# Two mixture-of-experts passes around a soft-capped attention block on 4096 tokens

A Trainium2 kernel in raw Bass, and a series of changes to it. Each change is traced through the code, then its result is given.

The kernel runs a shared-expert and routed-expert layer over eight chunks of 512 tokens, then attention over sixteen blocks of 256, then a second expert layer. Python generators under `Flow` decide at build time in which order instructions are put on the five queues `P`, `A`, `V`, `G` and `S`. Each `do` or `dma` returns a tag of semaphore, value and modelled time, and later instructions wait on those tags. Many SBUF buffers and the eight PSUM banks are handed out by `Slots` pools, whose releases carry the tags of the last users. Matmuls in F32R use high and low halves, many of them made by `split`, and routed rows travel through the DRAM tensors `slots0` and `slots1` by indirect scatters from `G`.

## The inputs

The reference program's inputs, by name, type and shape:

~~~text
L0_attn_X: float32 [16, 256, 256]
L0_attn_Wq: float32 [256, 512]
L0_attn_Wk: float32 [256, 256]
L0_attn_Wv: float32 [256, 256]
L0_attn_Wo: float32 [512, 256]
L0_ffn_w_norm: float32 [256]
L0_ffn_w_router: float32 [256, 32]
L0_ffn_w_gate: float32 [32, 256, 176]
L0_ffn_w_up: float32 [32, 256, 176]
L0_ffn_w_down: float32 [32, 176, 256]
L0_ffn_sw_gate: float32 [256, 704]
L0_ffn_sw_up: float32 [256, 704]
L0_ffn_sw_down: float32 [704, 256]
L0_ffn_w_shared_gate: float32 [256, 1]
~~~

## The kernel

This version passes the check below. Parts that the changes do not touch are left out, as marked.

~~~python
from contextlib import ExitStack
import concourse.bass as bass
from concourse import mybir
F32 = mybir.dt.float32
F32R = mybir.dt.float32r
BF16 = mybir.dt.bfloat16
I32 = mybir.dt.int32
ALU = mybir.AluOpType
ACTF = mybir.ActivationFunctionType
AX = mybir.AxisListType
def latest(tags):
    if tags is None:
        return 0.0
    if isinstance(tags, list):
        return max([latest(t) for t in tags], default=0.0)
    return tags[2]
class Queue:
    def __init__(self, e, sem):
        self.e, self.sem, self.n, self.seen, self.at = e, sem, 0, {}, 0.0
    def wait(self, *tags):
        for t in tags:
            if t is None:
                continue
            if isinstance(t, list):
                self.wait(*t)
                continue
            sem, val, _ = t
            if self.seen.get(sem.name, 0) < val:
                self.seen[sem.name] = val
                self.e.wait_ge(sem, val)
    def do(self, ns, fn, *tags):
        self.wait(*tags)
        self.n += 1
        fn(self.e).then_inc(self.sem, 1)
        self.at = max(self.at, latest(list(tags))) + ns
        return (self.sem, self.n, self.at + 130)
    def quiet(self, ns, fn, *tags):
        self.wait(*tags)
        fn(self.e)
        self.at = max(self.at, latest(list(tags))) + ns
    def dma(self, ns, fn, slot, *tags, hold=60):
        self.wait(*tags)
        slot[1] += 16
        fn(self.e).then_inc(slot[0], 16)
        self.at = max(self.at, latest(list(tags))) + hold
        return (slot[0], slot[1], self.at + ns)
class Flow:
    def __init__(self):
        self.todo, self.seq, self.now, self.ranks = [], 0, 0.0, {}
    def push(self, at, g, val=None):
        self.seq += 1
        self.todo.append((max(at, self.now), self.seq, g, val))
    def spawn(self, g, queue=None, rank=0):
        self.ranks[g] = (queue, rank)
        self.push(self.now, g)
    def order(self, step):
        at, seq, g, _ = step
        queue, rank = self.ranks[g]
        return (max(at, queue.at) if queue else at, rank, seq)
    def run(self):
        while self.todo:
            step = min(self.todo, key=self.order)
            self.todo.remove(step)
            at, _, g, val = step
            self.now = max(self.now, at)
            try:
                want = g.send(val)
            except StopIteration:
                continue
            if isinstance(want, Event):
                if want.fired:
                    self.push(latest(want.tags), g, want.tags)
                else:
                    want.waiting.append(g)
            elif isinstance(want, tuple) and isinstance(want[0], Slots):
                want[0].ask(g, *want[1:])
            else:
                self.push(latest(want), g)
class Event:
    def __init__(self, flow):
        self.flow, self.fired, self.tags, self.waiting = flow, False, [], []
    def fire(self, *tags):
        self.fired, self.tags = True, list(tags)
        for g in self.waiting:
            self.flow.push(latest(self.tags), g, self.tags)
        self.waiting = []
class Slots:
    def __init__(self, flow, bufs, free=None):
        self.flow, self.bufs, self.waiting = flow, list(bufs), []
        self.idle = [(i, b, free) for i, b in enumerate(self.bufs)]
    def ask(self, g, n, first=False):
        self.waiting.insert(0 if first else len(self.waiting), (g, n))
        self.serve()
    def serve(self):
        while self.waiting and self.waiting[0][1] <= len(self.idle):
            g, n = self.waiting.pop(0)
            self.idle.sort(key=lambda s: latest(s[2]))
            got, self.idle = self.idle[:n], self.idle[n:]
            self.flow.push(latest([s[2] for s in got]), g, got[0] if n == 1 else got)
    def release(self, i, *tags):
        self.idle.append((i, self.bufs[i], list(tags)))
        self.serve()
def ns_act(n, ap=0):
    return 70 + 0.833 * n + 93 * ap
def ns_dve(n, ap=0):
    return 68 + 1.042 * n + 61 * ap
def ns_fast(n, ap=0):
    return 68 + 0.521 * n + 61 * ap
def program(nc, x_in, wq, wk, wv, wo, w_norm, w_router, w_gate, w_up, w_down, s_gate, s_up, s_down,
            w_sg, cosd, sind, out):
    T, C, E, F, FS, CAP = 4096, 256, 32, 176, 704, 128
    NC, NB, R = 8, 16, 289
    PAD, GONE, FLOOR = -1.0e30, -3.0e38, -87.33655
    LATE = ((6, 7), (5, 6, 7))
    bufd = [nc.dram_tensor(f"slots{f}", [E * CAP, R], F32, kind="Internal").ap() for f in range(2)]
    acc0 = nc.dram_tensor("acc0", [T + 128, C], F32, kind="Internal").ap()
    accd = [acc0, out]
    def rows(d, c):
        return d[c * 512:(c + 1) * 512, :].rearrange("(i p) c -> p i c", p=128)
    ctx = ExitStack()
    with ctx:
        flow = Flow()
        def sb(name, shape, dt=F32, c=ctx):
            return c.enter_context(nc.sbuf_tensor(name, shape, dt))
        def sem(name):
            return ctx.enter_context(nc.semaphore(name))
        def event():
            return Event(flow)
        def events():
            return [[event() for _ in range(NC)] for _ in range(2)]
        def pool(bufs, free=None):
            return Slots(flow, bufs, free)
        P, A, V, G, S = (Queue(e, sem(n)) for e, n in ((nc.tensor, "s_pe"), (nc.scalar, "s_act"), (nc.vector, "s_dve"),
                                                        (nc.gpsimd, "s_pool"), (nc.sync, "s_sp")))
        def slot(name):
            return [sem(name), 0]
        ident = sb("ident", [128, 128])
        tri = sb("tri", [128, 128], BF16)
        onesb = sb("onesb", [128, 128], BF16)
        ones32 = sb("ones32", [128, 32])
        wn = sb("wn", [128, 2])
        eb = sb("eb", [128, 4, 32])
        tokid = sb("tokid", [128, 33], I32)
        cst = sb("cst", [128, 256])
        snt = sb("snt", [128, 256])
        wrg = sb("wrg", [128, 2, 33])
        sguh = sb("sguh", [128, 2, 1408], F32R)
        sgul = sb("sgul", [128, 2, 1408], F32R)
        swdh = sb("swdh", [128, 6, 256], F32R)
        swdl = sb("swdl", [128, 6, 256], F32R)
        wah = sb("wah", [128, 2, 1024], F32R)
        wal = sb("wal", [128, 2, 1024], F32R)
        woh = sb("woh", [128, 4, 256], F32R)
        wol = sb("wol", [128, 4, 256], F32R)
        XB = pool([sb(f"xb{i}", [128, 4, 256]) for i in range(4)])
        XNE = pool([sb(f"xne{i}", [128, 4, R]) for i in range(2)])
        XT = pool([(sb(f"xth{i}", [128, 2, 512], F32R), sb(f"xtl{i}", [128, 2, 512], F32R)) for i in range(3)])
        H = pool([(sb(f"hh{i}", [128, 512], F32R), sb(f"hl{i}", [128, 512], F32R)) for i in range(3)])
        XW = pool([sb(f"xw{i}", [128, 512]) for i in range(2)])
        TMP = pool([sb(f"tmp{i}", [128, 512]) for i in range(5)])
        def norm_set(i):
            return tuple(sb(f"n{n}{i}", sh, dt) for n, sh, dt in (("st", [128, 4, 6], F32), ("mv", [128, 4, 2], F32), ("a", [128, 8], F32),
                                                                  ("y", [128, 8], F32), ("t", [128, 8], F32), ("h", [128, 8], F32),
                                                                  ("i", [128, 8], I32), ("c", [128, 2, 4], F32)))
        NORM = pool([norm_set(i) for i in range(2)])
        ROUTE = pool([tuple(sb(f"r{n}{i}", sh, dt) for n, sh, dt in (
            ("dd", [128, 4, 36], F32), ("pr", [128, 4, 32], F32), ("mr", [128, 4, 36], F32), ("t1", [128, 4, 32], F32),
            ("k1", [128, 4, 32], F32), ("m8", [128, 4, 8], F32), ("mx", [128, 4], F32), ("den", [128, 8], F32), ("gn", [128, 4], F32),
            ("msk", [128, 4, 32], BF16))) for i in range(1)])
        RUN = [[sb(f"run{f}{i}", [128, 32], BF16) for i in range(2)] for f in range(2)]
        IX = pool([sb(f"ix{i}", [128, 4, 4], I32) for i in range(2)])
        SG = [[sb(f"sg{f}_{c}", [128, 8]) for c in range(NC)] for f in range(2)]
        BANK = pool([ctx.enter_context(nc.psum_tensor(f"ps{i}", [128, 512], F32)) for i in range(8)])
        d_x = [slot(f"d_x{i}") for i in range(4)]
        d_base = [slot(f"d_base{i}") for i in range(4)]
        d_scat = [slot(f"d_scat{i}") for i in range(2)]
        d_w = [slot(f"d_w{i}") for i in range(12)]
        d_raw = [slot(f"d_raw{i}") for i in range(2)]
        d_row = [slot(f"d_row{i}") for i in range(6)]
        d_y = slot("d_y")
        d_fill = [slot(f"d_fill{i}") for i in range(3)]
        d_x1 = [slot(f"d_x1{i}") for i in range(4)]
        chain = {"tag": None}
        t_wn = S.dma(2500, lambda e: e.dma_start(wn[:, :], w_norm.rearrange("(k p) -> p k", p=128), allow_slow_non_contiguous=True),
                     d_w[0])
        t_wr = [S.dma(2500, lambda e: e.dma_start(wrg[:, :, 0:32], w_router.rearrange("(k p) e -> p k e", p=128)), d_w[1]),
                S.dma(2500, lambda e: e.dma_start(wrg[:, :, 32:33], w_sg.rearrange("(k p) e -> p k e", p=128),
                                                  allow_slow_non_contiguous=True), d_w[2])]
        t = G.do(150, lambda e: e.memset(ident[:, :], 1.0))
# ... lines 190 to 199 left out
        def rsqrt(scr, n, *tags):
# ... lines 201 to 214 left out
            return t
        def stats(scr, xs, t_src, fr):
            st, mv = scr[0:2]
            t_st = []
            for i in range(len(t_src)):
                yield t_src[i]
                t_st.append(V.do(ns_dve(256), lambda e: e.bn_stats(st[:, i, :], xs[:, i, :]), t_src[i], fr))
            yield t_st
            return [V.do(75, lambda e: e.bn_aggr(mv[:, i, :], st[:, i, :]), t_st[i], fr) for i in range(len(t_src))]
        def split(eng, n, hi, lo, raw, *tags, low=None):
            if eng is V:
                th = V.do(ns_fast(n), lambda e: e.tensor_copy(hi, raw), *tags)
            elif eng is G:
                th = G.do(137 + 0.88 * n, lambda e: e.tensor_scalar(hi, raw, 1.0, 0.0, ALU.mult, ALU.add), *tags)
            else:
                th = A.do(ns_act(n), lambda e: e.activation(hi, raw, ACTF.Copy), *tags)
            yield th
            if low is G:
                tl = G.do(137 + 2.13 * n, lambda e: e.tensor_tensor(lo, raw, hi.bitcast(F32), ALU.subtract), th, *tags)
            else:
                tl = V.do(ns_dve(n), lambda e: e.tensor_tensor(lo, raw, hi.bitcast(F32), ALU.subtract), th, *tags)
            return [th, tl]
        def group(b, terms, ns, tags, first=True, last=True):
            n = len(terms)
            P.wait(*tags)
            P.at = max(P.at, latest(list(tags)))
            for j, (l, r) in enumerate(terms[:-1]):
                P.quiet(ns, lambda e: e.matmul(b, l, r, start=first and j == 0, stop=False))
            l, r = terms[-1]
            return P.do(ns, lambda e: e.matmul(b, l, r, start=first and n == 1, stop=last))
        def three(lh, ll, rh, rl):
            return [(lh, rh), (lh, rl), (ll, rh)]
        SRC, XWR, XR, BASE, STORE, ROUTED, DISPATCH, SU = (events() for _ in range(8))
        FILLED = event()
        src, xwr, xr, routed = {}, {}, {}, {}
        t_fill, t_dump = [None, None], []
        def front(f):
            for c in range(NC):
                yield SRC[f][c]
                i_x, xs, t_src = src[f, c]
                i_s, scr, fr = yield (NORM, 1)
                mv, na, ny, cab = scr[1], scr[2], scr[3], scr[7]
                t_mv = yield from stats(scr, xs, t_src, fr)
                yield t_mv
                ta = V.do(75, lambda e: e.tensor_scalar(na[:, 0:4], mv[:, :, 1], 1.0e-5, None, ALU.add), t_mv)
                tb = V.do(75, lambda e: e.tensor_scalar(na[:, 4:8], mv[:, :, 1], 1.0 + 1.0e-6, 1.0e-11, ALU.mult, ALU.add), t_mv)
                yield ta
                t_ry = yield from rsqrt(scr, 8, ta, tb)
                i_n, xn, fr_n = yield (XNE, 1)
                t_xn = []
                for i in range(4):
                    t_xn.append(V.do(ns_fast(256, 2), lambda e: e.tensor_scalar(
                        xn[:, i, 0:256], xs[:, i, :], mv[:, i, 0:1], ny[:, 4 + i:5 + i], ALU.subtract, ALU.mult), t_ry, fr_n))
                    yield t_ry
                t_tk = G.do(140, lambda e: e.tensor_copy(xn[:, :, 256:257].bitcast(I32), tokid[:, 4 * c:4 * c + 4].unsqueeze(2)),
                            fr_n, t_tok)
                flow.spawn(base(f, c, i_s, scr, xs, t_ry, t_xn))
                i_t, (xh, xl), fr_t = yield (XT, 1)
                xw = []
                for k in range(2):
                    yield t_xn[3]
                    i_b, b, fr = yield (BANK, 1)
                    P.wait(fr, t_xn, t_id)
                    for i in range(4):
                        t_tr = P.do(109, lambda e: e.transpose(b[:, i * 128:(i + 1) * 128], xn[:, i, k * 128:(k + 1) * 128],
                                                               ident[:, :]), t_xn[3])
                    yield t_tr
                    i_w, w, fr = yield (XW, 1)
                    t = A.do(ns_act(512, 1), lambda e: e.activation(w[:, :], b[:, :], ACTF.Copy, scale=wn[:, k:k + 1]), t_tr, fr, t_wn)
                    BANK.release(i_b, t)
                    xw.append((i_w, w, t))
                xwr[f, c] = (i_n, xn, [t_xn, t_tk], t_tr, xw)
                XWR[f][c].fire(xw[0][2], xw[1][2])
                t_hl = []
                for k in range(2):
                    _, w, t = xw[k]
                    yield t
                    t_hl += yield from split(G if f else A, 512, xh[:, k, :], xl[:, k, :], w[:, :], t, fr_t)
                xr[f, c] = (i_t, xh, xl, t_hl, i_x, xs)
                XR[f][c].fire(t_hl)
        def base(f, c, i_s, scr, xs, t_ry, t_xn):
            mv, ny, cab = scr[1], scr[3], scr[7]
            t_ca = V.do(75, lambda e: e.tensor_scalar(cab[:, 0, :], ny[:, 0:4], 0.5, 1.0, ALU.mult, ALU.add), t_ry)
# ... lines 298 to 311 left out
        def route(f):
            run_tag, run_read = None, None
            for c in range(NC):
# ... lines 315 to 324 left out
                L = lb[:, 0:132].rearrange("p (i e) -> p i e", i=4)
# ... lines 326 to 357 left out
                rsum = t1[:, 0, :]
                t_rs = V.do(202, lambda e: e.tensor_reduce(rsum, mk[:, :, :].rearrange("p i e -> p e i"), AX.X, ALU.add), t_mk, fr)
                yield [t_rs, t_p]
                if c:
                    run_tag = V.do(100, lambda e: e.tensor_tensor(rx[:, :], rsum, rn[:, :], ALU.add), t_rs, run_tag, run_read)
                else:
                    run_tag = V.do(100, lambda e: e.tensor_copy(rx[:, :], rsum), t_rs)
                run_read = t_pos
                t_sm = V.do(202, lambda e: e.tensor_reduce(den[:, 0:4], pr[:, :, :], AX.X, ALU.add), t_p, fr)
                t_s1 = V.do(70, lambda e: e.tensor_scalar(den[:, 4:8], den[:, 4:8], 1.0, None, ALU.add), t_eg)
                yield t_sm
                t_rc = V.do(119, lambda e: e.reciprocal(den[:, :], den[:, :]), t_sm, t_s1)
                yield t_rc
                sg = SG[f][c]
                t_sg = [V.do(73, lambda e: e.tensor_scalar(sg[:, 0:4], den[:, 0:4], 0.5, None, ALU.mult), t_rc),
                        V.do(73, lambda e: e.tensor_scalar(sg[:, 4:8], den[:, 4:8], 0.25 if f else 0.5, None, ALU.mult), t_rc)]
                sgt[f, c] = t_sg
                yield t_sg + [t_pos]
                t_pr = V.do(202, lambda e: e.tensor_tensor(pr[:, :, :], pr[:, :, :], sg[:, 0:4].unsqueeze(2).broadcast_to([128, 4, 32]),
                                                           ALU.mult), t_sg, t_sm)
                t_t1 = V.do(202, lambda e: e.scalar_tensor_tensor(out=t1[:, :, :], in0=pv[:, :, :], scalar=float(CAP), in1=mk[:, :, :],
                                                                  op0=ALU.is_lt, op1=ALU.mult), t_pos, run_tag)
                t_k1 = V.do(202, lambda e: e.tensor_tensor(k1[:, :, :], pv[:, :, :], eb[:, :, :], ALU.add), t_pos, t_eb, fr)
                BANK.release(i_b, t_k1, t_t1)
                yield t_k1
                t_wm = V.do(202, lambda e: e.tensor_tensor(xn[:, :, 257:289], pr[:, :, :], t1[:, :, :], ALU.mult), t_pr, t_t1, t_row)
                t_ky = V.do(202, lambda e: e.tensor_tensor(k1[:, :, :], k1[:, :, :], t1[:, :, :], ALU.mult), t_k1, t_t1)
                yield t_ky
                t_k8 = [V.do(102, lambda e: e.max(out=m8[:, i, :], in_=k1[:, i, :]), t_ky, t_mr) for i in range(4)]
                i_i, ix, fi = yield (IX, 1)
                yield t_k8
                t_ix = V.do(77, lambda e: e.tensor_scalar(ix[:, :, :], m8[:, :, 0:4], -1.0, None, ALU.add), t_k8, fi)
                ROUTE.release(i_r, t_ix, t_wm, t_p, t_pos, run_tag, t_sg)
                routed[f, c] = (i_n, xn, i_i, ix, [t_ix, t_wm, t_row], t_tr)
                ROUTED[f][c].fire(t_ix, t_wm)
                yield XR[f][c]
                for i_w, _, _ in xw:
                    XW.release(i_w, t_l, xr[f, c][3])
        def dispatch(f):
            t_sc = []
            yield FILLED
            for c in range(NC):
                yield ROUTED[f][c]
                i_n, xn, i_i, ix, tags, t_tr = routed[f, c]
                for i in range(4):
                    for k in range(4):
                        t = G.dma(2500, lambda e: e.indirect_dma_start(
                            out=bufd[f][:, :], out_offset=bass.IndirectOffsetOnAxis(ap=ix[:, i, k:k + 1], axis=0),
                            in_=xn[:, i, :], in_offset=None, bounds_check=E * CAP - 1, oob_is_err=False),
                            d_scat[i_n], tags, t_fill[f], hold=1040)
                        yield tags
                XNE.release(i_n, t, t_tr)
                IX.release(i_i, t)
                t_sc.append(t)
                DISPATCH[f][c].fire(t_sc)
        WSG = [event() for _ in range(6)]
        WSD = [event() for _ in range(6)]
        sgt = {}
        gu = {}
        GU = {(f, c, m): event() for f in range(2) for c in range(NC) for m in range(6)}
        HR = {(f, c, m): event() for f in range(2) for c in range(NC) for m in range(6)}
        hid = {}
        def gates(f, gate):
            for c in range(NC):
                yield XR[f][c]
                i_t, xh, xl, t_x, _, _ = xr[f, c]
                for m in range(6):
                    if (c, m) in gate:
                        yield gate[c, m]
                    t_w = yield WSG[m]
                    n = 1 if m == 5 else 2
                    got = yield (BANK, n)
                    bs = []
                    for w, (i_b, b, fr) in enumerate([got] if n == 1 else got):
                        cs = slice(m * 256 + w * 128, m * 256 + w * 128 + 128)
                        terms = []
                        for k in range(2):
                            terms += three(sguh[:, k, cs], sgul[:, k, cs], xh[:, k, :], xl[:, k, :])
                        bs.append((i_b, b, group(b[:, :], terms, 216, [fr, t_x, t_w])))
                    gu[f, c, m] = bs
                    GU[f, c, m].fire(bs[0][2])
                    if m == 5:
                        XT.release(i_t, bs[0][2])
                        SU[f][c].fire(bs[0][2])
                    yield bs[0][2]
        def acts(f):
            for c in range(NC):
                for m in range(6):
                    yield GU[f, c, m]
                    (i_g, gb, t_g), (i_u, ub, t_u) = gu[f, c, m][0], gu[f, c, m][-1]
                    p0 = 64 if m == 5 else 0
                    (i1, sgm, f1), (i2, hf, f2) = yield (TMP, 2)
                    if f == 0:
                        t_s = A.do(ns_act(512), lambda e: e.activation(sgm[p0:, :], gb[0:128 - p0, :], ACTF.Silu), t_g, f1)
                        if m < 5:
                            BANK.release(i_g, t_s)
                    else:
                        t_t = A.do(ns_act(512), lambda e: e.activation(sgm[p0:, :], gb[0:128 - p0, :], ACTF.Tanh, scale=0.5), t_g, f1)
                        src_g, t_c = gb, None
                        if m == 5:
                            src_g = hf
                            t_c = A.do(ns_act(512), lambda e: e.activation(hf[p0:, :], gb[0:128 - p0, :], ACTF.Copy), t_g, f2)
                        yield t_t
                        t_s = V.do(ns_dve(512), lambda e: e.scalar_tensor_tensor(out=sgm[p0:, :], in0=sgm[p0:, :], scalar=1.0,
                                                                                 in1=src_g[p0:, :], op0=ALU.add, op1=ALU.mult), t_t, t_c)
                        if m < 5:
                            BANK.release(i_g, t_s)
                    yield [t_s, t_u]
                    t_h = V.do(ns_dve(512), lambda e: e.tensor_tensor(hf[p0:, :], ub[p0:, :], sgm[p0:, :], ALU.mult), t_s, t_u, f2)
                    BANK.release(i_u, t_h)
                    TMP.release(i1, t_h)
                    yield t_h
                    i_h, (hh, hl), fr = yield (H, 1)
                    t_hl = yield from split(A, 512, hh[p0:, :], hl[p0:, :], hf[p0:, :], t_h, fr)
                    TMP.release(i2, t_hl)
                    hid[f, c, m] = (i_h, hh, hl, t_hl)
                    HR[f, c, m].fire(t_hl)
        def downs(f):
            for c in range(NC):
                for m in range(6):
                    yield HR[f, c, m]
                    t_w = yield WSD[m]
                    i_h, hh, hl, t_h = hid[f, c, m]
                    p0 = 64 if m == 5 else 0
                    if m == 0:
                        D = yield (BANK, 2)
                    for i in range(4):
                        _, b, fr = D[i // 2]
                        o = b[:, (i % 2) * 256:(i % 2) * 256 + 256]
                        cs = slice(i * 128, (i + 1) * 128)
                        t = group(o, three(hh[p0:, cs], hl[p0:, cs], swdh[p0:, m, :], swdl[p0:, m, :]), 109, [fr, t_h, t_w],
                                  m == 0 and i % 2 == 0, m == 5 and i % 2 == 1)
                    H.release(i_h, t)
                flow.spawn(finish(f, c, D, t))
        def finish(f, c, D, t_d):
            _, _, _, _, i_x, xs = xr[f, c]
            sg = SG[f][c]
            late = c in LATE[f]
            t_b = yield BASE[f][c]
            yield t_d
            fr_x = t_b
            if late:
                i_x, xs, fr_x = yield (XB, 1)
            t_ev = []
            for i in range(4):
                i_b, b, _ = D[i // 2]
                o = b[:, (i % 2) * 256:(i % 2) * 256 + 256]
                s = sg[:, 4 + i:5 + i]
                if late:
                    t = A.do(ns_act(256, 1), lambda e: e.activation(xs[:, i, :], o, ACTF.Copy, scale=s), t_d, sgt[f, c], fr_x)
                else:
                    t = V.do(ns_dve(256, 1), lambda e: e.scalar_tensor_tensor(out=xs[:, i, :], in0=o, scalar=s, in1=xs[:, i, :],
                                                                              op0=ALU.mult, op1=ALU.add), t_d, sgt[f, c], fr_x)
                t_ev.append(t)
                if i % 2:
                    BANK.release(i_b, t_ev[i - 1], t)
                yield t_d
            yield t_ev
            if late:
                i_c, _, fr = yield (CHAIN, 1)
                t = G.dma(3500, lambda e: e.dma_start(rows(accd[f], c), xs[:, :, :], accum_op=ALU.add), d_y, t_ev, fr, t_b, hold=1040)
                CHAIN.release(i_c, t)
            else:
                t = S.dma(4500, lambda e: e.dma_start(rows(accd[f], c), xs[:, :, :]), d_base[i_x], t_ev)
            XB.release(i_x, t)
            STORE[f][c].fire(t)
        CHAIN = pool([0])
        DONE = [event(), event()]
        EY = [[event() for _ in range(E)] for _ in range(2)]
        def expert_bufs(c, f, free):
            def t(n, shape, dt=F32):
                return sb(f"{n}_{f}", shape, dt, c)
            return (pool([(t(f"ra{i}", [128, 704]), t(f"rb{i}", [88, 512])) for i in range(2)], free),
                    pool([(t(f"ah{i}", [128, 704], F32R), t(f"al{i}", [128, 704], F32R)) for i in range(3)], free),
                    pool([(t(f"bh{i}", [88, 512], F32R), t(f"bl{i}", [88, 512], F32R)) for i in range(4)], free),
                    pool([t(f"row{i}", [128, R]) for i in range(6)], free),
                    pool([(t(f"eh{i}", [128, 2, 128], F32R), t(f"el{i}", [128, 2, 128], F32R)) for i in range(2)], free),
                    pool([(t(f"es{i}", [128, 176]), t(f"ef{i}", [128, 176])) for i in range(2)], free),
                    pool([(t(f"th{i}", [88, 256], F32R), t(f"tl{i}", [88, 256], F32R)) for i in range(2)], free),
                    pool([t(f"ey{i}", [128, 256]) for i in range(2)], free))
        def experts(f, bufs):
            RAW, WA, WB, ROW, XE, HE, HT, Y = bufs
            names = ("raw", "w", "row", "x", "g", "h", "t", "y")
            ev = {n: [event() for _ in range(E)] for n in names}
            ev["y"] = EY[f]
            val = {}
            def load_weights():
                for e_ in range(E):
                    i, (ra, rb), fr = yield (RAW, 1)
                    v = ra[:, :].rearrange("p (k w f) -> p k w f", k=2, w=2)
                    S.dma(3500, lambda e: e.dma_start(v[:, :, 0, :], w_gate[e_].rearrange("(k p) f -> p k f", p=128)), d_raw[i], fr)
                    S.dma(3500, lambda e: e.dma_start(v[:, :, 1, :], w_up[e_].rearrange("(k p) f -> p k f", p=128)), d_raw[i])
                    t = S.dma(3500, lambda e: e.dma_start(rb[:, :].rearrange("p (k n) -> p k n", k=2),
                                                          w_down[e_].rearrange("(k p) f -> p k f", p=88)), d_raw[i])
                    val["raw", e_] = (i, ra, rb, t)
                    ev["raw"][e_].fire(t)
            def split_weights():
                for e_ in range(E):
                    yield ev["raw"][e_]
                    i, ra, rb, t = val["raw", e_]
                    ja, (ah, al), fa = yield (WA, 1)
                    jb, (bh, bl), fb = yield (WB, 1)
                    yield t
                    tb = yield from split(G, 512, bh[:, :], bl[:, :], rb[:, :], t, fb)
                    ta = yield from split(A, 704, ah[:, :], al[:, :], ra[:, :], t, fa)
                    RAW.release(i, ta, tb)
                    val["w", e_] = (ja, ah, al, jb, bh, bl, ta, tb)
                    ev["w"][e_].fire(ta, tb)
            def load_rows():
                t_sc = yield DISPATCH[f][NC - 1]
                for e_ in range(E):
                    i, rw, fr = yield (ROW, 1)
                    t = S.dma(2800, lambda e: e.dma_start(rw[:, :], bufd[f][e_ * CAP:(e_ + 1) * CAP, :]), d_row[i], fr, t_sc)
                    val["row", e_] = (i, rw, t)
                    ev["row"][e_].fire(t)
            def transposes():
                for e_ in range(E):
# ... lines 575 to 590 left out
                    ev["x"][e_].fire(th, tl)
            def gate():
                for e_ in range(E):
                    yield ev["w"][e_]
# ... lines 595 to 679 left out
        def attention(c_, free):
            def t(n, shape, dt=F32):
                return sb(n, shape, dt, c_)
            KQ = pool([(t(f"qh{i}", [128, 4, 256], F32R), t(f"ql{i}", [128, 4, 256], F32R), t(f"kh{i}", [128, 2, 256], F32R),
# ... lines 684 to 686 left out
            YT = pool([(t(f"yh{i}", [128, 512], F32R), t(f"yl{i}", [128, 512], F32R)) for i in range(2)], free)
            X1 = pool([t(f"x1{i}", [128, 2, 256]) for i in range(3)], free)
            print('left', nc.sbuf_bytes_remaining)
            def load_x1():
                t_c = yield DONE[0]
                for b_ in range(NB):
                    t_s = yield STORE[0][b_ // 2]
                    i, xs, fr = yield (X1, 1)
                    src_ = acc0[b_ * 256:(b_ + 1) * 256, :].rearrange("(i p) c -> p i c", p=128)
                    t = S.dma(3500, lambda e: e.dma_start(xs[:, :, :], src_), d_x1[i], fr, t_c[0], t_s)
                    x1s[b_] = (i, xs, t)
                    X1R[b_].fire(t)
# ... lines 699 to 762 left out
            def ready(b_, left):
                left["n"] -= 1
                if not left["n"]:
                    KQR[b_].fire([kq[b_][k] for k in kq[b_] if k != "set"])
# ... lines 767 to 786 left out
            UR = {(b_, hf): event() for b_ in range(NB) for hf in range(2)}
            YR = {(b_, hf): event() for b_ in range(NB) for hf in range(2)}
            yt = {}
            def scores():
                for b_ in range(NB):
                    tk = yield KQR[b_]
                    _, qh, ql, kh, kl, _ = kq[b_]["set"]
                    for hf in range(2):
                        units[b_, hf] = {}
                        for kt in (1, 0):
# ... lines 797 to 801 left out
                            for n, (kk, qq) in enumerate(((kh, qh), (kh, ql), (kl, qh))):
                                for j in range(4):
                                    _, b, fr = bk[j]
                                    o = b[:, 0:512 - 256 * kt].rearrange("p (h q) -> p h q", h=2)
                                    ps = slice(32 * j, 32 * j + 32)
                                    fn = lambda e: e.matmul(o, kk[ps, hf, ks], qq[ps, 2 * hf:2 * hf + 2, qs], start=n == 0, stop=n == 2)
                                    if n == 2:
                                        ts.append(P.do(216 - 107 * kt, fn, fr))
                                    else:
                                        P.quiet(216 - 107 * kt, fn, fr)
                                if n < 2:
                                    yield (None, 0, P.at + 300)
                            for j in range(4):
                                flow.spawn(unit(b_, hf, kt, j, bk[j][0], bk[j][1], pp[j], ts[j]))
                            yield ts[3]
                    CS[b_].fire(ts[3])
            def unit(b_, hf, kt, j, i_b, b, p_, t):
                yield t
                i, p, fr = p_
                n = 512 - 256 * kt
                tt = A.do(ns_act(n), lambda e: e.activation(p[:, :], b[:, 0:n], ACTF.Tanh, scale=1.0 / 800.0), t, fr)
                BANK.release(i_b, tt)
                yield tt
                te = A.do(ns_act(n), lambda e: e.activation(p[:, :], p[:, :], ACTF.Exp, scale=50.0), tt)
                yield te
                pv = p[:, :].rearrange("p (h q) -> p h q", h=2)[:, :, 0:128]
                tm = G.do(360, lambda e: e.affine_select(out=pv, in_=pv, pattern=[[0, 2], [1, 128]], compare_op=ALU.is_ge, fill=0.0,
                                                         base=0, channel_multiplier=-1), te)
                u = units[b_, hf]
                u[kt, j] = (i, p, tm)
                if len(u) == 8:
                    UR[b_, hf].fire([x[2] for x in u.values()])
# ... lines 834 to 918 left out
            for g in (project(), scores(), values()):
                flow.spawn(g, P)
        def load_x():
            for c in range(NC):
                i, xs, fr = yield (XB, 1)
                t = S.dma(4500, lambda e: e.dma_start(xs[:, :, :], rows(x_in, c)), d_x[i], fr)
                src[0, c] = (i, xs, [t] * 4)
                SRC[0][c].fire(t)
                if c == 0:
                    started.fire()
                    yield t
# ... lines 930 to 936 left out
        def shared_weights(t_raw, t_rawd):
            yield t_raw
            for m in range(6):
                cs = slice(m * 256, min(m * 256 + 256, 1408))
                t = yield from split(A, 512, sguh[:, :, cs], sgul[:, :, cs], wide[:, :, cs], t_raw)
                WSG[m].fire(t)
            yield t_rawd
            for m in range(6):
                p0 = 64 if m == 5 else 0
                t = yield from split(A, 256, swdh[p0:, m, :], swdl[p0:, m, :], wided[p0:, m, :], t_rawd)
                WSD[m].fire(t)
        def attention_weights(t_ra, t_ro):
# ... lines 949 to 965 left out
            WO_.fire(ts)
        def main():
            t_done = yield DISPATCH_READY
            stage.close()
            scope = ExitStack()
            experts(0, expert_bufs(scope, 0, t_done))
            t = yield DONE[0]
            scope.close()
            scope = ExitStack()
            attention(scope, t)
            t = yield X2E
            free = t + [(q.sem, q.n, q.at) for q in (P, V, A, G)]
            scope.close()
            scope = ExitStack()
            experts(1, expert_bufs(scope, 1, free))
            yield DONE[1]
            scope.close()
        DISPATCH_READY = event()
        def stage_done():
            t = []
            for ev in WSG + WSD + [WA_, WO_]:
                t += yield ev
            DISPATCH_READY.fire(t, t_fill, t_dump)
        wv5 = wide[:, :, 0:1280].rearrange("p k (m w n) -> p k m w n", m=5, w=2)
        started = event()
        def loads():
            yield started
            for w, s in enumerate((s_gate, s_up)):
                for k in range(2):
                    S.dma(6000, lambda e: e.dma_start(wv5[:, k, :, w, :], s[k * 128:(k + 1) * 128, 0:640].rearrange("p (m n) -> p m n", m=5)),
                          d_w[3])
            for w, s in enumerate((s_gate, s_up)):
                t_raw = S.dma(9000, lambda e: e.dma_start(wide[:, :, 1280 + 64 * w:1344 + 64 * w],
                                                          s[:, 640:704].rearrange("(k p) n -> p k n", p=128)), d_w[3])
            S.dma(9000, lambda e: e.dma_start(wided[:, 0:5, :], s_down[0:640, :].rearrange("(m p) n -> p m n", p=128)), d_w[4])
            t_rawd = S.dma(12000, lambda e: e.dma_start(wided[64:128, 5, :], s_down[640:704, :]), d_w[4])
            flow.spawn(shared_weights(t_raw, t_rawd))
            yield SRC[0][1]
            t = G.do(300, lambda e: e.memset(tmpl[:, :], 0.0))
            t_tm = G.do(100, lambda e: e.tensor_copy(tmpl[:, 256:257].bitcast(I32), tokid[:, 32:33]), t, t_tok)
            for f in range(2):
                t_fill[f] = S.dma(25000, lambda e: e.dma_start(bufd[f].rearrange("(s p) r -> p s r", p=128),
                                                               tmpl[:, :].unsqueeze(1).broadcast_to([128, E, R])), d_fill[f], t_tm)
                t_dump.append(S.dma(3000, lambda e: e.dma_start(accd[f][T:T + 128, :], tmpl[:, 0:256]), d_fill[2], t_tm))
                if f == 0:
                    FILLED.fire(t_fill[0])
                    yield SRC[0][4]
                    for s, c0, wd in ((wq, 0, 512), (wk, 512, 256), (wv, 768, 256)):
                        t_ra = S.dma(9000, lambda e: e.dma_start(widea[:, :, c0:c0 + wd], s.rearrange("(k p) n -> p k n", p=128)), d_w[7])
                    wov = wo.rearrange("(f j h d) n -> f h j d n", f=2, j=4, h=2)
                    for g in range(2):
                        for h in range(2):
                            for j in range(4):
                                t_ro = S.dma(9000, lambda e: e.dma_start(wideo[32 * j:32 * j + 32, 2 * g + h, :], wov[g, h, j]), d_w[8])
                    flow.spawn(attention_weights(t_ra, t_ro))
                    t_cs.extend([S.dma(4000, lambda e: e.dma_start(cst[:, :], cosd), d_w[5]),
                                 S.dma(4000, lambda e: e.dma_start(snt[:, :], sind), d_w[6])])
            flow.spawn(stage_done())
        gate0 = {(6, 0): DISPATCH[0][NC - 1], (7, 0): EY[0][12], (7, 3): EY[0][28]}
        gate1 = {(6, 0): CS[NB - 1]}
        for g in (load_x(), loads(), front(0), route(0), acts(0), main(), front(1), route(1), acts(1)):
            flow.spawn(g)
        for f, gate in ((0, gate0), (1, gate1)):
            flow.spawn(gates(f, gate), P, 2)
            flow.spawn(downs(f), P, 1)
            flow.spawn(dispatch(f), G, 1)
        flow.run()
        assert DONE[1].fired
        S.wait(*DONE[1].tags, *[ev.tags for ev in STORE[1]])
_INS = ("L0_attn_X", "L0_attn_Wq", "L0_attn_Wk", "L0_attn_Wv", "L0_attn_Wo", "L0_ffn_w_norm", "L0_ffn_w_router", "L0_ffn_w_gate",
        "L0_ffn_w_up", "L0_ffn_w_down", "L0_ffn_sw_gate", "L0_ffn_sw_up", "L0_ffn_sw_down", "L0_ffn_w_shared_gate")
def rope_tables():
    import numpy as np
    d = np.arange(32)
    inv = (np.float32(1.0) / np.float32(10000.0) ** ((2 * (d % 16)).astype(np.float32) / np.float32(32))).astype(np.float32)
    ang = (inv[:, None] * np.arange(256, dtype=np.float32)[None, :]).astype(np.float32)
    sign = np.where(d < 16, -1.0, 1.0).astype(np.float32)[:, None]
    return np.tile(np.cos(ang), (4, 1)).astype(np.float32), np.tile(np.sin(ang) * sign, (4, 1)).astype(np.float32)
def kernel(**inputs):
    import numpy as _np
    import concourse.bacc as _bacc
    from concourse import mybir as _mybir
    from concourse.bass_utils import run_bass_kernel_spmd as _run
    nc = _bacc.Bacc("TRN2", target_bir_lowering=False, num_devices=1)
    arrays, args = {}, []
    for name in _INS:
# ... lines 1052 to 1057 left out
    for name, a in arrays.items():
        args.append(nc.dram_tensor(name, a.shape, _mybir.dt.from_np(a.dtype), kind="ExternalInput").ap())
    args.append(nc.dram_tensor("out_0", (4096 + 128, 256), _mybir.dt.float32, kind="ExternalOutput").ap())
# ... lines 1061 to 1064 left out
~~~

## The check

Each version is built for the chip and then run in the instruction-level simulator with its race detector on. The run must end, and the outputs must be finite and agree with the reference within bounds. A version can fail by a data race (a PSUM bank conflict among them), a semaphore race, a deadlock, NaN or inf, wrong values, a read of memory that it has not written, or a refusal by the build. The simulator fills memory that was never written with NaN and refuses most reads of bytes that still belong to an earlier tile.

## Change 1, to the kernel above

~~~diff
--- before.py
+++ after.py
@@ -809,8 +809,6 @@
                                         ts.append(P.do(216 - 107 * kt, fn, fr))
                                     else:
                                         P.quiet(216 - 107 * kt, fn, fr)
-                                if n < 2:
-                                    yield (None, 0, P.at + 300)
                             for j in range(4):
                                 flow.spawn(unit(b_, hf, kt, j, bk[j][0], bk[j][1], pp[j], ts[j]))
                             yield ts[3]
~~~

The change removes the yield after the first and second passes of `scores`, so all twelve matmuls of a unit group are issued on P without a pause. Two things are to be checked: whether every semaphore value that P now waits for is produced by work not queued behind that wait, and whether each bank in `bk` still receives its three terms as one accumulation after its `fr` tags.

The removed line yields `(None, 0, P.at + 300)`. Its first entry is no `Slots`, so `Flow.run` reads it as a time and pushes the generator back; it carries no semaphore and asks for no slot. The waits left in the twelve matmuls are those on `fr`, which is what `Slots.release` stored. Each tag in `fr` was returned by a `do` or `dma` that had already put the incrementing instruction into its stream, so each producer precedes P's wait in build order and none is queued behind it.

The four `j` of a pass write four banks, `bk[0]` to `bk[3]`, each a `BANK` slot of its own. Pass n == 0 sets `start=True`, n == 1 adds, and n == 2 sets `stop=True`. Each bank thus gets `kh` with `qh`, `kh` with `ql`, then `kl` with `qh`; the first waits for `fr`, and later passes find `seen` at that value. The Trainium skill (TensorE: Matmul & The Clock Gate) states that matmuls complete in program order. `ts[j]`, taken at n == 2, therefore covers all three terms before `unit` reads the bank.

Verdict: it passes the check.

Result: the version passed the check.

## Change 2, on top of change 1

This one passes the check and is taken as given; some later changes start from it.

~~~diff
--- before.py
+++ after.py
@@ -111,7 +111,7 @@
     T, C, E, F, FS, CAP = 4096, 256, 32, 176, 704, 128
     NC, NB, R = 8, 16, 289
     PAD, GONE, FLOOR = -1.0e30, -3.0e38, -87.33655
-    LATE = ((6, 7), (5, 6, 7))
+    LATE = ((4, 5, 6, 7), (5, 6, 7))
     bufd = [nc.dram_tensor(f"slots{f}", [E * CAP, R], F32, kind="Internal").ap() for f in range(2)]
     acc0 = nc.dram_tensor("acc0", [T + 128, C], F32, kind="Internal").ap()
     accd = [acc0, out]
@@ -141,6 +141,7 @@
         wn = sb("wn", [128, 2])
         eb = sb("eb", [128, 4, 32])
         tokid = sb("tokid", [128, 33], I32)
+        blank = sb("blank", [1, 1])
         cst = sb("cst", [128, 256])
         snt = sb("snt", [128, 256])
         wrg = sb("wrg", [128, 2, 33])
@@ -420,10 +421,10 @@
         def gates(f, gate):
             for c in range(NC):
                 yield XR[f][c]
+                if gate[c] is not None:
+                    yield gate[c]
                 i_t, xh, xl, t_x, _, _ = xr[f, c]
                 for m in range(6):
-                    if (c, m) in gate:
-                        yield gate[c, m]
                     t_w = yield WSG[m]
                     n = 1 if m == 5 else 2
                     got = yield (BANK, n)
@@ -1019,14 +1020,13 @@
                     t_cs.extend([S.dma(4000, lambda e: e.dma_start(cst[:, :], cosd), d_w[5]),
                                  S.dma(4000, lambda e: e.dma_start(snt[:, :], sind), d_w[6])])
             flow.spawn(stage_done())
-        gate0 = {(6, 0): DISPATCH[0][NC - 1], (7, 0): EY[0][12], (7, 3): EY[0][28]}
-        gate1 = {(6, 0): CS[NB - 1]}
-        for g in (load_x(), loads(), front(0), route(0), acts(0), main(), front(1), route(1), acts(1)):
+        gate0 = [None] * 6 + [DISPATCH[0][NC - 1], DONE[0]]
+        gate1 = [None] * 6 + [CS[NB - 1]] * 2
+        for g in (load_x(), loads(), front(0), route(0), dispatch(0), acts(0), main(), front(1), route(1), dispatch(1), acts(1)):
             flow.spawn(g)
         for f, gate in ((0, gate0), (1, gate1)):
             flow.spawn(gates(f, gate), P, 2)
             flow.spawn(downs(f), P, 1)
-            flow.spawn(dispatch(f), G, 1)
         flow.run()
         assert DONE[1].fired
         S.wait(*DONE[1].tags, *[ev.tags for ev in STORE[1]])
~~~

## Change 3, to the kernel above

~~~diff
--- before.py
+++ after.py
@@ -141,6 +141,7 @@
         wn = sb("wn", [128, 2])
         eb = sb("eb", [128, 4, 32])
         tokid = sb("tokid", [128, 33], I32)
+        blank = sb("blank", [1, 1])
         cst = sb("cst", [128, 256])
         snt = sb("snt", [128, 256])
         wrg = sb("wrg", [128, 2, 33])
@@ -168,12 +169,14 @@
             ("k1", [128, 4, 32], F32), ("m8", [128, 4, 8], F32), ("mx", [128, 4], F32), ("den", [128, 8], F32), ("gn", [128, 4], F32),
             ("msk", [128, 4, 32], BF16))) for i in range(1)])
         RUN = [[sb(f"run{f}{i}", [128, 32], BF16) for i in range(2)] for f in range(2)]
-        IX = pool([sb(f"ix{i}", [128, 4, 4], I32) for i in range(2)])
+        IX = pool([sb(f"ix{i}", [128, 5, 4], I32) for i in range(2)])
         SG = [[sb(f"sg{f}_{c}", [128, 8]) for c in range(NC)] for f in range(2)]
         BANK = pool([ctx.enter_context(nc.psum_tensor(f"ps{i}", [128, 512], F32)) for i in range(8)])
         d_x = [slot(f"d_x{i}") for i in range(4)]
         d_base = [slot(f"d_base{i}") for i in range(4)]
-        d_scat = [slot(f"d_scat{i}") for i in range(2)]
+        d_scat = [sem(f"d_scat{i}") for i in range(2)]
+        TAKEN = [[nc.gpsimd.alloc_register(f"taken{i}_{j}") for j in range(4)] for i in range(2)]
+        confirmed = [None, None]
         d_w = [slot(f"d_w{i}") for i in range(12)]
         d_raw = [slot(f"d_raw{i}") for i in range(2)]
         d_row = [slot(f"d_row{i}") for i in range(6)]
@@ -378,38 +381,50 @@
                 t_t1 = V.do(202, lambda e: e.scalar_tensor_tensor(out=t1[:, :, :], in0=pv[:, :, :], scalar=float(CAP), in1=mk[:, :, :],
                                                                   op0=ALU.is_lt, op1=ALU.mult), t_pos, run_tag)
                 t_k1 = V.do(202, lambda e: e.tensor_tensor(k1[:, :, :], pv[:, :, :], eb[:, :, :], ALU.add), t_pos, t_eb, fr)
-                BANK.release(i_b, t_k1, t_t1)
+                t_mn = V.do(202, lambda e: e.tensor_reduce(mx[0:1, :], pv[0:1, :, :], AX.X, ALU.min), t_pos, t_d)
+                BANK.release(i_b, t_k1, t_t1, t_mn)
                 yield t_k1
                 t_wm = V.do(202, lambda e: e.tensor_tensor(xn[:, :, 257:289], pr[:, :, :], t1[:, :, :], ALU.mult), t_pr, t_t1, t_row)
                 t_ky = V.do(202, lambda e: e.tensor_tensor(k1[:, :, :], k1[:, :, :], t1[:, :, :], ALU.mult), t_k1, t_t1)
                 yield t_ky
                 t_k8 = [V.do(102, lambda e: e.max(out=m8[:, i, :], in_=k1[:, i, :]), t_ky, t_mr) for i in range(4)]
                 i_i, ix, fi = yield (IX, 1)
+                t_fl = V.do(70, lambda e: e.tensor_scalar(ix[0:1, 4, :], mx[0:1, :], 1.0, None, ALU.mult), t_mn, fi)
                 yield t_k8
-                t_ix = V.do(77, lambda e: e.tensor_scalar(ix[:, :, :], m8[:, :, 0:4], -1.0, None, ALU.add), t_k8, fi)
-                ROUTE.release(i_r, t_ix, t_wm, t_p, t_pos, run_tag, t_sg)
-                routed[f, c] = (i_n, xn, i_i, ix, [t_ix, t_wm, t_row], t_tr)
+                t_ix = V.do(77, lambda e: e.tensor_scalar(ix[:, 0:4, :], m8[:, :, 0:4], -1.0, None, ALU.add), t_k8, fi)
+                ROUTE.release(i_r, t_ix, t_fl, t_wm, t_p, t_pos, run_tag, t_sg)
+                routed[f, c] = (i_n, xn, i_i, ix, [t_ix, t_fl, t_wm, t_row], t_tr)
                 ROUTED[f][c].fire(t_ix, t_wm)
                 yield XR[f][c]
                 for i_w, _, _ in xw:
                     XW.release(i_w, t_l, xr[f, c][3])
         def dispatch(f):
-            t_sc = []
             yield FILLED
             for c in range(NC):
                 yield ROUTED[f][c]
                 i_n, xn, i_i, ix, tags, t_tr = routed[f, c]
+                regs = TAKEN[c % 2]
+                yield tags
+                G.quiet(500, lambda e: e.load(regs, ix[0:1, 4, :]), tags, t_fill[f], confirmed[c % 2])
                 for i in range(4):
-                    for k in range(4):
-                        t = G.dma(2500, lambda e: e.indirect_dma_start(
-                            out=bufd[f][:, :], out_offset=bass.IndirectOffsetOnAxis(ap=ix[:, i, k:k + 1], axis=0),
-                            in_=xn[:, i, :], in_offset=None, bounds_check=E * CAP - 1, oob_is_err=False),
-                            d_scat[i_n], tags, t_fill[f], hold=1040)
-                        yield tags
-                XNE.release(i_n, t, t_tr)
-                IX.release(i_i, t)
-                t_sc.append(t)
-                DISPATCH[f][c].fire(t_sc)
+                    with nc.gpsimd.If_lt(regs[i], CAP):
+                        for k in range(4):
+                            G.quiet(1040 if c < 3 else 0, lambda e: e.indirect_dma_start(
+                                out=bufd[f][:, :], out_offset=bass.IndirectOffsetOnAxis(ap=ix[:, i, k:k + 1], axis=0),
+                                in_=xn[:, i, :], in_offset=None, bounds_check=E * CAP - 1, oob_is_err=False).then_inc(d_scat[f], 16))
+                    yield tags
+                flow.spawn(sent(f, c, regs, i_n, i_i, t_tr), G, 1)
+        def sent(f, c, regs, i_n, i_i, t_tr):
+            yield (None, 0, G.at + (2500 if c < 3 else 0))
+            for i in range(4):
+                with nc.gpsimd.If_lt(regs[i], CAP):
+                    G.e.wait_ge(d_scat[f], 64 * (4 * c + i + 1))
+                    G.quiet(60, lambda e: e.memset(blank[:, :], 0.0))
+            t = G.do(60, lambda e: e.memset(blank[:, :], 0.0))
+            confirmed[c % 2] = t
+            XNE.release(i_n, t, t_tr)
+            IX.release(i_i, t)
+            DISPATCH[f][c].fire(t)
         WSG = [event() for _ in range(6)]
         WSD = [event() for _ in range(6)]
         sgt = {}
~~~

The change loads per-tile minimum positions into registers, issues a tile's scatters only below `CAP`, and moves the completion waits into `sent`, with one `d_scat` semaphore per pass. Two things are to be checked: whether `d_scat[f]` at `64 * (4 * c + i + 1)` proves that chunk `c`'s scatters through tile `i` have landed, and whether every tile skipped by `If_lt(regs[i], CAP)` has no token to store.

Each scatter adds 16 to `d_scat[f]`, so a tile is worth 64 and a chunk 256. The first wait of `sent(0, 0)` is for 64, meant as chunk 0's tile 0. Chunk 1 needs nothing from `sent(0, 0)`: `IX` and `XNE` have two buffers, and `confirmed[1]` is None. `sent` first yields to 2500 past `G.at`, so `dispatch(0)` goes on with chunk 1: a load at 500 and four scatters at 1040. Only when it yields after that tile is `sent` due, with the smaller `seq`.

Scatters 17 to 20 of the pass thus stand ahead of the wait. The Trainium skill (DMA: Bandwidth & Descriptors) says engines finish independently, so increments of a later DMA can fill an earlier one's count. Either chunk can bring the value to 64, and the wait does not prove which tile landed, on a chip as well.

`If_lt` tests the minimum of `pv` in partition 0 of each tile against the `CAP` that `t_t1` uses; it does not decide here. A second fault, unordered memsets of `blank`, comes only after this first wait.

Verdict: it fails with a semaphore race.

Result: the version failed with a semaphore race.

~~~text
SemaphoreRace: Pool (I-985) waits for semaphore $113 d_scat0 >= 64, which can be met by Pool (I-460) (incremented it to 16), Pool (I-463) (incremented it to 32), Pool (I-466) (incremented it to 48), Pool (I-469) (incremented it to 64) and also by Pool (I-906) (incremented it to 272), Pool (I-909) (incremented it to 288), Pool (I-912) (incremented it to 304), Pool (I-915) (incremented it to 320): on hardware the wait may pass after either.
~~~

## Change 4, to the kernel above

~~~diff
--- before.py
+++ after.py
@@ -141,6 +141,7 @@
         wn = sb("wn", [128, 2])
         eb = sb("eb", [128, 4, 32])
         tokid = sb("tokid", [128, 33], I32)
+        blank = sb("blank", [1, 1])
         cst = sb("cst", [128, 256])
         snt = sb("snt", [128, 256])
         wrg = sb("wrg", [128, 2, 33])
@@ -168,12 +169,14 @@
             ("k1", [128, 4, 32], F32), ("m8", [128, 4, 8], F32), ("mx", [128, 4], F32), ("den", [128, 8], F32), ("gn", [128, 4], F32),
             ("msk", [128, 4, 32], BF16))) for i in range(1)])
         RUN = [[sb(f"run{f}{i}", [128, 32], BF16) for i in range(2)] for f in range(2)]
-        IX = pool([sb(f"ix{i}", [128, 4, 4], I32) for i in range(2)])
+        IX = pool([sb(f"ix{i}", [128, 17], I32) for i in range(2)])
         SG = [[sb(f"sg{f}_{c}", [128, 8]) for c in range(NC)] for f in range(2)]
         BANK = pool([ctx.enter_context(nc.psum_tensor(f"ps{i}", [128, 512], F32)) for i in range(8)])
         d_x = [slot(f"d_x{i}") for i in range(4)]
         d_base = [slot(f"d_base{i}") for i in range(4)]
-        d_scat = [slot(f"d_scat{i}") for i in range(2)]
+        d_scat = [[sem(f"d_scat{f}{i}") for i in range(2)] for f in range(2)]
+        TAKEN = [nc.gpsimd.alloc_register(f"full{i}") for i in range(2)]
+        confirmed = [None, None]
         d_w = [slot(f"d_w{i}") for i in range(12)]
         d_raw = [slot(f"d_raw{i}") for i in range(2)]
         d_row = [slot(f"d_row{i}") for i in range(6)]
@@ -378,38 +381,53 @@
                 t_t1 = V.do(202, lambda e: e.scalar_tensor_tensor(out=t1[:, :, :], in0=pv[:, :, :], scalar=float(CAP), in1=mk[:, :, :],
                                                                   op0=ALU.is_lt, op1=ALU.mult), t_pos, run_tag)
                 t_k1 = V.do(202, lambda e: e.tensor_tensor(k1[:, :, :], pv[:, :, :], eb[:, :, :], ALU.add), t_pos, t_eb, fr)
-                BANK.release(i_b, t_k1, t_t1)
+                t_mn = V.do(202, lambda e: e.tensor_reduce(mx[0:1, :], pv[0:1, :, :], AX.X, ALU.min), t_pos, t_d)
+                BANK.release(i_b, t_k1, t_t1, t_mn)
                 yield t_k1
+                t_full = V.do(70, lambda e: e.tensor_scalar(gn[0:1, :], mx[0:1, :], float(CAP), None, ALU.is_ge), t_mn, t_eg)
                 t_wm = V.do(202, lambda e: e.tensor_tensor(xn[:, :, 257:289], pr[:, :, :], t1[:, :, :], ALU.mult), t_pr, t_t1, t_row)
                 t_ky = V.do(202, lambda e: e.tensor_tensor(k1[:, :, :], k1[:, :, :], t1[:, :, :], ALU.mult), t_k1, t_t1)
                 yield t_ky
                 t_k8 = [V.do(102, lambda e: e.max(out=m8[:, i, :], in_=k1[:, i, :]), t_ky, t_mr) for i in range(4)]
                 i_i, ix, fi = yield (IX, 1)
+                t_fn = V.do(70, lambda e: e.tensor_reduce(mx[0:1, 0:1], gn[0:1, :], AX.X, ALU.add), t_full)
                 yield t_k8
-                t_ix = V.do(77, lambda e: e.tensor_scalar(ix[:, :, :], m8[:, :, 0:4], -1.0, None, ALU.add), t_k8, fi)
-                ROUTE.release(i_r, t_ix, t_wm, t_p, t_pos, run_tag, t_sg)
-                routed[f, c] = (i_n, xn, i_i, ix, [t_ix, t_wm, t_row], t_tr)
+                t_fl = V.do(70, lambda e: e.tensor_copy(ix[0:1, 16:17], mx[0:1, 0:1]), t_fn, fi)
+                t_ix = V.do(77, lambda e: e.tensor_scalar(ix[:, 0:16].rearrange("p (i k) -> p i k", i=4), m8[:, :, 0:4], -1.0, None,
+                                                          ALU.add), t_k8, fi)
+                ROUTE.release(i_r, t_ix, t_fl, t_wm, t_p, t_pos, run_tag, t_sg)
+                routed[f, c] = (i_n, xn, i_i, ix, [t_ix, t_fl, t_wm, t_row], t_tr)
                 ROUTED[f][c].fire(t_ix, t_wm)
                 yield XR[f][c]
                 for i_w, _, _ in xw:
                     XW.release(i_w, t_l, xr[f, c][3])
         def dispatch(f):
-            t_sc = []
             yield FILLED
             for c in range(NC):
                 yield ROUTED[f][c]
                 i_n, xn, i_i, ix, tags, t_tr = routed[f, c]
+                n = TAKEN[c % 2]
+                yield tags
+                G.quiet(500, lambda e: e.load(n, ix[0:1, 16:17]), tags, t_fill[f], confirmed[c % 2])
                 for i in range(4):
-                    for k in range(4):
-                        t = G.dma(2500, lambda e: e.indirect_dma_start(
-                            out=bufd[f][:, :], out_offset=bass.IndirectOffsetOnAxis(ap=ix[:, i, k:k + 1], axis=0),
-                            in_=xn[:, i, :], in_offset=None, bounds_check=E * CAP - 1, oob_is_err=False),
-                            d_scat[i_n], tags, t_fill[f], hold=1040)
-                        yield tags
-                XNE.release(i_n, t, t_tr)
-                IX.release(i_i, t)
-                t_sc.append(t)
-                DISPATCH[f][c].fire(t_sc)
+                    with nc.gpsimd.If_lt(n, 4 - i):
+                        for k in range(4):
+                            G.quiet(1040 if c < 3 else 0, lambda e: e.indirect_dma_start(
+                                out=bufd[f][:, :], out_offset=bass.IndirectOffsetOnAxis(ap=ix[:, 4 * i + k:4 * i + k + 1], axis=0),
+                                in_=xn[:, i, :], in_offset=None, bounds_check=E * CAP - 1, oob_is_err=False).then_inc(d_scat[f][c % 2], 16))
+                    yield tags
+                flow.spawn(sent(f, c, n, i_n, i_i, t_tr), G, 1)
+        def sent(f, c, n, i_n, i_i, t_tr):
+            yield (None, 0, G.at + (2500 if c < 3 else 0))
+            for i in range(4):
+                with nc.gpsimd.If_eq(n, 3 - i):
+                    G.e.wait_ge(d_scat[f][c % 2], 64 * (4 * (c // 2) + i + 1))
+                    G.quiet(60, lambda e: e.memset(blank[:, :], 0.0))
+            t = G.do(60, lambda e: e.memset(blank[:, :], 0.0))
+            confirmed[c % 2] = t
+            XNE.release(i_n, t, t_tr)
+            IX.release(i_i, t)
+            DISPATCH[f][c].fire(t)
         WSG = [event() for _ in range(6)]
         WSD = [event() for _ in range(6)]
         sgt = {}
~~~

The change counts each chunk's full tiles into a register, skips their scatters, and lets `sent` wait on a `d_scat` semaphore per pass and chunk parity. Two things are to be checked: whether the threshold on `d_scat[f][c % 2]` is reached exactly when all of chunk `c`'s issued scatters have landed, and whether the `n` skipped tiles are always the last ones and hold no token under `CAP`.

`sent` takes at most one branch, `If_eq(n, 3 - i)`, so i + 1 equals 4 - n, the number of tiles issued. Chunks of one parity share `d_scat[f][c % 2]`, and the load for chunk c waits for `confirmed[c % 2]`, set by chunk c - 2. One chunk is therefore in flight per semaphore, and for chunk 0 with n = 0 the threshold is 64 * 4 = 256, its sixteen scatters. `If_lt(n, 4 - i)` runs tiles below 4 - n, so the skipped ones are the last n; that the full tiles are the last ones rests on `pv`, whose lines are left out. Neither place decides here.

What decides is `blank`. Inside the branch, `G.quiet` issues a memset of `blank[:, :]` without an increment. The next line, `t = G.do(60, ...)`, writes the same element with no tag. The Trainium skill (GPSIMD Engine Reference) says consecutive Pool instructions are no barrier between cores, and the check wants a semaphore between the two writes; there is none. This is a data race in chunk 0's `sent`. A chip would not be harmed: both memsets store 0.0 in partition 0, served by one core.

Verdict: it fails with a data race.

Result: the version failed with a data race.

~~~text
RaceCondition: Single-core race (core 0)
WRITE(blank) without proper synchronization with prior op WRITE(blank) which is Pool instruction #46, but this WRITE is only synchronized with Pool instructions through #25.
Prior Instruction I-996 :  PL Memset wait:S[d_scat00]>=256 out=[dt.float32@blank_set:[[1, 1], [1, 1]]] mode=Const constant=0 
Current Instruction I-998 :  PL Memset out=[dt.float32@blank_set:[[1, 1], [1, 1]]] mode=Const constant=0  update:S[s_pool]++1
~~~

## Change 5, on top of change 2

~~~diff
--- before.py
+++ after.py
@@ -111,7 +111,7 @@
     T, C, E, F, FS, CAP = 4096, 256, 32, 176, 704, 128
     NC, NB, R = 8, 16, 289
     PAD, GONE, FLOOR = -1.0e30, -3.0e38, -87.33655
-    LATE = ((4, 5, 6, 7), (5, 6, 7))
+    LATE = ((6, 7), (5, 6, 7))
     bufd = [nc.dram_tensor(f"slots{f}", [E * CAP, R], F32, kind="Internal").ap() for f in range(2)]
     acc0 = nc.dram_tensor("acc0", [T + 128, C], F32, kind="Internal").ap()
     accd = [acc0, out]
@@ -141,7 +141,6 @@
         wn = sb("wn", [128, 2])
         eb = sb("eb", [128, 4, 32])
         tokid = sb("tokid", [128, 33], I32)
-        blank = sb("blank", [1, 1])
         cst = sb("cst", [128, 256])
         snt = sb("snt", [128, 256])
         wrg = sb("wrg", [128, 2, 33])
@@ -524,7 +523,6 @@
             STORE[f][c].fire(t)
         CHAIN = pool([0])
         DONE = [event(), event()]
-        EY = [[event() for _ in range(E)] for _ in range(2)]
         def expert_bufs(c, f, free):
             def t(n, shape, dt=F32):
                 return sb(f"{n}_{f}", shape, dt, c)
@@ -540,7 +538,6 @@
             RAW, WA, WB, ROW, XE, HE, HT, Y = bufs
             names = ("raw", "w", "row", "x", "g", "h", "t", "y")
             ev = {n: [event() for _ in range(E)] for n in names}
-            ev["y"] = EY[f]
             val = {}
             def load_weights():
                 for e_ in range(E):
~~~

The change returns pass 0's `LATE` to chunks 6 and 7, and removes `blank` and the shared `EY` events. Two things are to be checked: whether `XB` still serves every request while chunks 4 and 5 keep their buffers until `finish(0, c)` stores them, and whether every use of the expert output events goes through `ev["y"]` with no reader of `EY` left.

`XB` has four buffers, and `load_x` asks for eight, one per chunk. With `late` false, `finish(0, c)` for chunks 0 to 5 skips `yield (XB, 1)`, updates `xs` in place and ends in `XB.release(i_x, t)` with its store's tag. It asks for no second buffer, and `gate0` is None at indices 0 to 5, so chunks 4 and 5 each return a buffer by ungated work. Those two cover the requests of `finish(0, 6)` and `finish(0, 7)`. Where pass 1 takes buffers first, `finish(1, c)` returns them the same way for chunks 0 to 4, ungated too. A waiting `finish` holds two of eight banks, which leaves six for pairs in `gates` and `downs`.

`names` contains "y", so the comprehension already makes 32 events for `ev["y"]` in each call of `experts(f)`. The removed line only replaced that list by `EY[f]`. `gate0` of the version it starts from holds `DISPATCH[0][NC - 1]` and `DONE[0]`, so it reads no `EY`; definition and assignment go together, and `ev["y"]` keeps its 32 events per pass.

Verdict: it passes the check.

Result: the version passed the check.

## Change 6, on top of change 1

~~~diff
--- before.py
+++ after.py
@@ -1019,9 +1019,9 @@
                     t_cs.extend([S.dma(4000, lambda e: e.dma_start(cst[:, :], cosd), d_w[5]),
                                  S.dma(4000, lambda e: e.dma_start(snt[:, :], sind), d_w[6])])
             flow.spawn(stage_done())
-        gate0 = {(6, 0): DISPATCH[0][NC - 1], (7, 0): EY[0][12], (7, 3): EY[0][28]}
-        gate1 = {(6, 0): CS[NB - 1]}
-        for g in (load_x(), loads(), front(0), route(0), acts(0), main(), front(1), route(1), acts(1)):
+        gate0 = [None] * 6 + [DISPATCH[0][NC - 1], DONE[0]]
+        gate1 = [None] * 6 + [CS[NB - 1]] * 2
+        for g in (load_x(), loads(), front(0), route(0), dispatch(0), acts(0), main(), front(1), route(1), dispatch(1), acts(1)):
             flow.spawn(g)
         for f, gate in ((0, gate0), (1, gate1)):
             flow.spawn(gates(f, gate), P, 2)
~~~

The change turns `gate0` and `gate1` into per-chunk lists and adds `dispatch(0)` and `dispatch(1)` to the generators spawned without a queue. Two things are to be checked: whether each chunk is dispatched once, so that its `XNE` and `IX` slots are released once, and whether the test `(c, m) in gate` in `gates` holds chunks 6 and 7 wherever the schedule needs it.

`flow.spawn(dispatch(f), G, 1)` stays in the last loop, while the tuple above it now also holds `dispatch(0)` and `dispatch(1)`. Two generators thus walk each pass. Both read `routed[0, 0]`, and each issues sixteen scatters, so chunk 0 gets 32 with the same `ix` columns and `xn` rows. The second copy's `G.dma` waits only for `tags` and `t_fill[f]`; neither is a value of `d_scat`. Its first scatter writes rows of `slots0` that the first copy's first scatter also writes, and issue order on `G` does not order when DMAs land. That is a data race on `slots0`.

The double `XNE.release` and `IX.release` are a second fault: one index enters `idle` twice, and `front` may refill `xn` while the second copy still reads it, which would harm a chip. The race comes first, since the second copy scatters before it releases.

`gate0` is a list of None and `Event`, so `(c, m) in gate` is never true and no chunk is held. That changes the order in which work is issued and slots are asked for, while tags still carry the waits.

Verdict: it fails with a data race.

Result: the version failed with a data race.

~~~text
RaceCondition: Single-core race (core 0)
WRITE(slots0) without proper synchronization with prior op WRITE(slots0) that updates d_scat0 to 16, but this WRITE only waited on d_scat0 >= 0. Both are SDMA packets (numbered per (queue, engine) ring, over the whole run, in the order their producers registered them): prior is packet #0 on SWDGE queue 0 (qPoolDynamic) engine 0; current is packet #16 on SWDGE queue 0 (qPoolDynamic) engine 0: same ring (engine 0), but no packet from #0 up to (not including) #16 carries DMB or WB, and a bit on the later packet itself orders nothing before it. Remedy: DMB or WB on the earlier packet (or one betwe [cut]
[cut]
~~~

## Change 7, on top of change 2

~~~diff
--- before.py
+++ after.py
@@ -111,7 +111,7 @@
     T, C, E, F, FS, CAP = 4096, 256, 32, 176, 704, 128
     NC, NB, R = 8, 16, 289
     PAD, GONE, FLOOR = -1.0e30, -3.0e38, -87.33655
-    LATE = ((4, 5, 6, 7), (5, 6, 7))
+    LATE = ((6, 7), (5, 6, 7))
     bufd = [nc.dram_tensor(f"slots{f}", [E * CAP, R], F32, kind="Internal").ap() for f in range(2)]
     acc0 = nc.dram_tensor("acc0", [T + 128, C], F32, kind="Internal").ap()
     accd = [acc0, out]
@@ -141,7 +141,6 @@
         wn = sb("wn", [128, 2])
         eb = sb("eb", [128, 4, 32])
         tokid = sb("tokid", [128, 33], I32)
-        blank = sb("blank", [1, 1])
         cst = sb("cst", [128, 256])
         snt = sb("snt", [128, 256])
         wrg = sb("wrg", [128, 2, 33])
@@ -469,7 +468,8 @@
                     TMP.release(i1, t_h)
                     yield t_h
                     i_h, (hh, hl), fr = yield (H, 1)
-                    t_hl = yield from split(A, 512, hh[p0:, :], hl[p0:, :], hf[p0:, :], t_h, fr)
+                    t_hl = yield from split(A, 512, hh[p0:, :], hl[p0:, :], hf[p0:, :], t_h, fr,
+                                            low=G if f == 0 and c > 2 and m in (1, 3) else V)
                     TMP.release(i2, t_hl)
                     hid[f, c, m] = (i_h, hh, hl, t_hl)
                     HR[f, c, m].fire(t_hl)
@@ -491,7 +491,7 @@
                     H.release(i_h, t)
                 flow.spawn(finish(f, c, D, t))
         def finish(f, c, D, t_d):
-            _, _, _, _, i_x, xs = xr[f, c]
+            i_x, xs, _ = src[f, c]
             sg = SG[f][c]
             late = c in LATE[f]
             t_b = yield BASE[f][c]
@@ -524,7 +524,6 @@
             STORE[f][c].fire(t)
         CHAIN = pool([0])
         DONE = [event(), event()]
-        EY = [[event() for _ in range(E)] for _ in range(2)]
         def expert_bufs(c, f, free):
             def t(n, shape, dt=F32):
                 return sb(f"{n}_{f}", shape, dt, c)
@@ -540,7 +539,6 @@
             RAW, WA, WB, ROW, XE, HE, HT, Y = bufs
             names = ("raw", "w", "row", "x", "g", "h", "t", "y")
             ev = {n: [event() for _ in range(E)] for n in names}
-            ev["y"] = EY[f]
             val = {}
             def load_weights():
                 for e_ in range(E):
~~~

The change moves some low-half subtractions in `acts(0)` to G, makes `finish` read `src`, restores pass 0's `LATE` to chunks 6 and 7, and removes `blank` and `EY`. Two things are to be checked: whether G's write of `hl` is ordered before `downs` reads it and before `hf` is reused, and whether `src[f, c]` names the `XB` buffer that `finish` must update in both passes.

In pass 0, for chunks 3 to 7 and `m` 1 or 3, `split` takes `low is G`; elsewhere `low=V` falls to the `else` line. G's subtraction reads `hf` and `hh` and writes `hl`, all in SBUF, and waits for `th`, `t_h` and `fr`: A's high half, V's write of `hf`, and the `H` slot's last reader. `split` returns `[th, tl]`. That list goes to `hid`, so `group` in `downs` makes P wait on `s_pool` before reading `hl`. The same list goes to `TMP.release(i2, t_hl)`, so the next holder of `hf` waits for both readers.

`front` unpacks `i_x, xs, t_src = src[f, c]` and stores the same `i_x, xs` at the end of `xr[f, c]`. `finish` now takes that pair from its source. The key contains f, so a pass 1 entry cannot replace one of pass 0, and `finish` is spawned after `XR[f][c]` has fired, when the entry exists. Late chunks 6 and 7 of pass 0 replace the pair by a fresh `XB` buffer, while chunks 4 and 5 update and release their own.

Verdict: it passes the check.

Result: the version passed the check.
